# A change to a kernel

A Trainium2 kernel in raw Bass. Each change is traced through the code before it is run; then its result is given, and at the end why.

## The inputs

From the reference program:

~~~python
kernel_name = 'mk_dlrm_tower_d1_rec_r8_317a8e'
~~~

The reference program's inputs, by name, type and shape:

~~~text
r_dense_features: float32 [512, 128]
ids: int32 [512, 26]
tbl_0: float32 [12500, 128]
tbl_1: float32 [1250, 128]
tbl_2: float32 [1000, 128]
tbl_3: float32 [1250, 128]
tbl_4: float32 [1000, 128]
tbl_5: float32 [1000, 128]
tbl_6: float32 [12500, 128]
tbl_7: float32 [125000, 128]
tbl_8: float32 [1000, 128]
tbl_9: float32 [12500, 128]
tbl_10: float32 [12500, 128]
tbl_11: float32 [1250, 128]
tbl_12: float32 [1250, 128]
tbl_13: float32 [1000, 128]
tbl_14: float32 [1000, 128]
tbl_15: float32 [12500, 128]
tbl_16: float32 [1000, 128]
tbl_17: float32 [1250, 128]
tbl_18: float32 [1000, 128]
tbl_19: float32 [12500, 128]
tbl_20: float32 [12500, 128]
tbl_21: float32 [12500, 128]
tbl_22: float32 [1000, 128]
tbl_23: float32 [1000, 128]
tbl_24: float32 [1250, 128]
tbl_25: float32 [1000, 128]
W_top1: float32 [607, 512]
b_top1: float32 [512]
W_top2: float32 [512, 256]
b_top2: float32 [256]
W_top3: float32 [256, 1]
~~~

## The kernel

This version passes the check below.

~~~python
import concourse.bass as bass
from concourse import mybir
from contextlib import ExitStack
import numpy as np
BATCH, FEATURES, DIM = 512, 27, 128
TABLES = FEATURES - 1
HIDDEN1, HIDDEN2 = 512, 256
TILE = 128
TILES = BATCH // TILE
QUAD = 32
GROUP = 4
GROUPS = [list(range(g, min(g + GROUP, FEATURES))) for g in range(0, FEATURES, GROUP)]
RECTS = [(1, 0, 14, 14, 13), (1, 0, 7, 7, 7), (1, 14, 7, 21, 6), (3, 0, 3, 3, 4), (3, 0, 2, 1, 2), (3, 3, 3, 4, 3), (1, 21, 5, 22, 5)]
STEP = 7
ROWS = sum(r[0] * r[2] * r[4] for r in RECTS)
KT = [(k, min(128, ROWS - k)) for k in range(0, ROWS, 128)]
def dlrm(nc, dense, ids, tables, w1, b1, w2, b2, w3, out):
    fp32 = mybir.dt.float32
    ALU = mybir.AluOpType
    ACT = mybir.ActivationFunctionType
    H1 = HIDDEN1 // 128
    H2 = HIDDEN2 // 128
    NK = len(KT) + 2
    ctx = ExitStack()
    with ctx:
        sb = lambda n, s, d=fp32: ctx.enter_context(nc.sbuf_tensor(n, s, d))
        pb = lambda n, s, d=fp32: ctx.enter_context(nc.psum_tensor(n, s, d))
        sem = lambda n: ctx.enter_context(nc.semaphore(n))
        ids_sb = sb("ids_sb", [128, TILES, TABLES], mybir.dt.int32)
        rows = sb("rows", [128, TILES, FEATURES, DIM])
        ident = sb("ident", [128, 128])
        ones = sb("ones", [128, 128])
        xT = sb("xT", [128, TILE, QUAD])
        dT = sb("dT", [128, TILE])
        gT = sb("gT", [128, FEATURES, QUAD])
        zc = sb("zc", [128, ROWS])
        zT = sb("zT", [128, len(KT), TILE])
        w1_sb = sb("w1_sb", [128, NK, HIDDEN1])
        wd = sb("wd", [128, HIDDEN1])
        w2_sb = sb("w2_sb", [128, H1, HIDDEN2])
        w3_sb = sb("w3_sb", [128, H2])
        b1_sb = sb("b1_sb", [128, H1])
        b2_sb = sb("b2_sb", [128, H2])
        h1 = sb("h1", [128, H1, TILE])
        h2 = sb("h2", [128, H2, TILE])
        y = sb("y", [1, TILES, TILE])
        pX = [pb(f"pX{i}", [128, GROUP, 128]) for i in range(2)]
        pG = pb("pG", [128, 2, 512])
        pZ = pb("pZ", [128, len(KT), TILE])
        pH = pb("pH", [128, H1, TILE])
        pH2 = pb("pH2", [128, H2, TILE])
        pY = pb("pY", [1, TILE])
        s_ids = sem("s_ids"); s_dense = sem("s_dense"); s_w = sem("s_w"); s_cst = sem("s_cst")
        s_rows = [[sem(f"s_rows{t}_{g}") for g in range(len(GROUPS))] for t in range(TILES)]
        s_tp = sem("s_tp"); s_xa = sem("s_xa"); s_xd = sem("s_xd"); s_pad = sem("s_pad")
        s_gram = sem("s_gram"); s_gt = sem("s_gt"); s_zp = sem("s_zp"); s_zc = sem("s_zc")
        s_h1p = sem("s_h1p"); s_h1 = sem("s_h1"); s_h2p = sem("s_h2p"); s_h2 = sem("s_h2")
        s_yp = sem("s_yp"); s_y = sem("s_y"); s_out = sem("s_out"); s_wd = sem("s_wd"); s_id = sem("s_id")
        s_gtd = sem("s_gtd")
        NG = len(GROUPS)
        def gT_rect(n, f0, nf, g0, ng):
            a = gT[:, f0:f0 + nf, g0:g0 + ng]
            p, fa, ga = a.ap
            return bass.AP(a.tensor, a.offset, [p, [STEP * (QUAD + 1), n], fa, ga])
        block = ctx.enter_context(nc.Block())
        @block.sync
        def _(sp):
            sp.dma_start(ids_sb[:], ids.rearrange("(p t) f -> p t f", t=TILES)).then_inc(s_ids, 16)
            sp.dma_start(rows[:, :, 0, :], dense.rearrange("(p t) d -> p t d", t=TILES)).then_inc(s_dense, 16)
            sp.dma_start(w1_sb[:], w1).then_inc(s_w, 16)
            sp.dma_start(w2_sb[:], w2.rearrange("(k p) n -> p k n", p=128)).then_inc(s_w, 16)
            with nc.allow_non_contiguous_dma(reason="small"):
                sp.dma_start(w3_sb[:], w3.rearrange("(k p) o -> p (k o)", p=128)).then_inc(s_w, 16)
                sp.dma_start(b1_sb[:], b1.rearrange("(k p) -> p k", p=128)).then_inc(s_w, 16)
                sp.dma_start(b2_sb[:], b2.rearrange("(k p) -> p k", p=128)).then_inc(s_w, 16)
            sp.wait_ge(s_y, TILES)
            sp.dma_start(out.rearrange("(p t) o -> o t p", t=TILES), y[:]).then_inc(s_out, 16) if False else None
            with nc.allow_non_contiguous_dma(reason="small"):
                sp.dma_start(out.rearrange("(p t) o -> o t p", t=TILES), y[:]).then_inc(s_out, 16)
            sp.wait_ge(s_out, 16)
        @block.gpsimd
        def _(pool):
            pool.memset(ones[:], 1.0).then_inc(s_cst, 1)
            pool.wait_ge(s_cst, 1)
            pool.affine_select(out=ident[:], in_=ones[:], compare_op=ALU.is_equal, fill=0.0, base=0,
                               pattern=[[-1, 128]], channel_multiplier=1).then_inc(s_id, 1)
            pool.wait_ge(s_ids, 16)
            for t in range(TILES):
                for g, group in enumerate(GROUPS):
                    for f in group:
                        if f:
                            pool.indirect_dma_start(
                                out=rows[:, t, f, :], out_offset=None, in_=tables[f - 1],
                                in_offset=bass.IndirectOffsetOnAxis(ap=ids_sb[:, t, f - 1:f], axis=0)).then_inc(s_rows[t][g], 16)
        @block.vector
        def _(dve):
            dve.memset(xT[:, :, FEATURES:QUAD], 0.0).then_inc(s_pad, 1)
            dve.wait_ge(s_w, 80)
            nc.vector.tensor_add(wd[:], w1_sb[:, NK - 2, :], w1_sb[:, NK - 1, :]).then_inc(s_wd, 1)
            for t in range(TILES):
                for g, group in enumerate(GROUPS):
                    if g % 2 == 1:
                        dve.wait_ge(s_tp, NG * t + g + 1)
                        if t:
                            dve.wait_ge(s_gram, t)
                        n = len(group)
                        nc.vector.tensor_copy(xT[:, :, group[0]:group[0] + n], pX[g % 2][:, 0:n, :].rearrange("p f b -> p b f")).then_inc(s_xd, 1)
                    else:
                        pass
                dve.wait_ge(s_gram, t + 1)
                if t:
                    dve.wait_ge(s_zp, t)
                nc.vector.transpose(gT[:], pG[:, :, 0:16 * FEATURES].rearrange("p h (m g) -> p g h m", g=FEATURES)).then_inc(s_gtd, 1)
                dve.wait_ge(s_gtd, t + 1)
                at = 0
                for n, f0, nf, g0, ng in RECTS:
                    size = nf * ng
                    src = gT_rect(n, f0, nf, g0, ng)
                    last = nc.vector.tensor_copy(zc[:, at:at + n * size].rearrange("p (n f g) -> p n f g", n=n, g=ng), src)
                    at += n * size
                last.then_inc(s_gt, 1)
        @block.scalar
        def _(act):
            for t in range(TILES):
                for g, group in enumerate(GROUPS):
                    if g % 2 == 0:
                        act.wait_ge(s_tp, NG * t + g + 1)
                        if t:
                            act.wait_ge(s_gram, t)
                        n = len(group)
                        nc.scalar.copy(xT[:, :, group[0]:group[0] + n], pX[g % 2][:, 0:n, :].rearrange("p f b -> p b f")).then_inc(s_xa, 1)
                        if g == 0:
                            if t:
                                act.wait_ge(s_h1p, t)
                            nc.scalar.copy(dT[:], pX[0][:, 0, :]).then_inc(s_xa, 1)
                act.wait_ge(s_zp, t + 1)
                for j, (_, k) in enumerate(KT):
                    nc.scalar.copy(zT[0:k, j, :], pZ[0:k, j, :]).then_inc(s_zc, 1)
                act.wait_ge(s_h1p, t + 1)
                for n in range(H1):
                    nc.scalar.activation(h1[:, n, :], pH[:, n, :], ACT.Relu, bias=b1_sb[:, n:n + 1]).then_inc(s_h1, 1)
                act.wait_ge(s_h2p, t + 1)
                for n in range(H2):
                    nc.scalar.activation(h2[:, n, :], pH2[:, n, :], ACT.Relu, bias=b2_sb[:, n:n + 1]).then_inc(s_h2, 1)
                act.wait_ge(s_yp, t + 1)
                nc.scalar.copy(y[:, t, :], pY[:]).then_inc(s_y, 1)
        @block.tensor
        def _(pe):
            pe.wait_ge(s_id, 1)
            pe.wait_ge(s_dense, 16)
            for t in range(TILES):
                for g, group in enumerate(GROUPS):
                    pe.wait_ge(s_rows[t][g], 16 * sum(1 for f in group if f))
                    if g % 2 == 0 and (t or g):
                        pe.wait_ge(s_xa, 5 * t + (g // 2 + 1 if g else 0))
                    if g % 2 == 1 and (t or g > 1):
                        pe.wait_ge(s_xd, 3 * t + g // 2)
                    for i, f in enumerate(group):
                        last = nc.tensor.transpose(pX[g % 2][:, i, :], rows[:, t, f, :], ident[:])
                    last.then_inc(s_tp, 1)
                pe.wait_ge(s_xa, (t + 1) * 5)
                pe.wait_ge(s_xd, (t + 1) * 3)
                if t == 0:
                    pe.wait_ge(s_pad, 1)
                if t:
                    pe.wait_ge(s_gt, t)
                for m in range(QUAD):
                    for s in range(4):
                        b = QUAD * s + m
                        c = (m % 16) * FEATURES
                        last = nc.tensor.matmul(pG[QUAD * s:QUAD * s + QUAD, m // 16, c:c + FEATURES], xT[:, b, :], xT[:, b, 0:FEATURES], start=True, stop=True)
                last.then_inc(s_gram, 1)
                pe.wait_ge(s_gt, t + 1)
                if t:
                    pe.wait_ge(s_zc, 3 * t)
                for j, (a, k) in enumerate(KT):
                    last = nc.tensor.transpose(pZ[0:k, j, :], zc[:, a:a + k], ident[:])
                last.then_inc(s_zp, 1)
                if t == 0:
                    pe.wait_ge(s_wd, 1)
                    pe.wait_ge(s_w, 80)
                pe.wait_ge(s_zc, 3 * (t + 1))
                if t:
                    pe.wait_ge(s_h1, H1 * t)
                for n in range(H1):
                    c = slice(n * 128, n * 128 + 128)
                    nc.tensor.matmul(pH[:, n, :], wd[:, c], dT[:], start=True, stop=False)
                    for j, (_, k) in enumerate(KT):
                        last = nc.tensor.matmul(pH[:, n, :], w1_sb[0:k, j, c], zT[0:k, j, :], start=False, stop=j == len(KT) - 1)
                last.then_inc(s_h1p, 1)
                pe.wait_ge(s_h1, H1 * (t + 1))
                if t:
                    pe.wait_ge(s_h2, H2 * t)
                for n in range(H2):
                    for k in range(H1):
                        last = nc.tensor.matmul(pH2[:, n, :], w2_sb[:, k, n * 128:n * 128 + 128], h1[:, k, :], start=k == 0, stop=k == H1 - 1)
                last.then_inc(s_h2p, 1)
                pe.wait_ge(s_h2, H2 * (t + 1))
                if t:
                    pe.wait_ge(s_y, t)
                for k in range(H2):
                    last = nc.tensor.matmul(pY[:], w3_sb[:, k:k + 1], h2[:, k, :], start=k == 0, stop=k == H2 - 1)
                last.then_inc(s_yp, 1)
def lay_w1(w):
    laid = np.zeros((128 * len(KT), HIDDEN1), w.dtype)
    first = [DIM]
    for f in range(FEATURES):
        first.append(first[f] + FEATURES - 1 - f)
    at = 0
    for n, f0, nf, g0, ng in RECTS:
        for k in range(n):
            for f in range(f0 + k * STEP, f0 + k * STEP + nf):
                for g in range(g0 + k * STEP, g0 + k * STEP + ng):
                    if f < g:
                        laid[at] = w[first[f] + g - f - 1]
                    at += 1
    row = first[-1]
    laid = np.concatenate([laid.reshape(len(KT), 128, HIDDEN1).transpose(1, 0, 2), np.zeros((128, 2, HIDDEN1), w.dtype)], 1)
    laid[:, -2] = w[0:DIM]
    laid[:, -1] = w[row:row + DIM]
    return laid
def kernel(**inputs):
    import concourse.bacc as bacc
    from concourse.bass_utils import run_bass_kernel_spmd
    nc = bacc.Bacc("TRN2", target_bir_lowering=False, num_devices=1)
    arrays = {n: np.ascontiguousarray(a) for n, a in inputs.items()}
    arrays["W_top1"] = lay_w1(arrays["W_top1"])
    ap = {n: nc.dram_tensor(n, a.shape, mybir.dt.from_np(a.dtype), kind="ExternalInput").ap() for n, a in arrays.items()}
    out = nc.dram_tensor("y_out", (BATCH, 1), mybir.dt.float32, kind="ExternalOutput").ap()
    dlrm(nc, ap["r_dense_features"], ap["ids"], [ap[f"tbl_{i}"] for i in range(TABLES)], ap["W_top1"], ap["b_top1"],
         ap["W_top2"], ap["b_top2"], ap["W_top3"], out)
    r = run_bass_kernel_spmd(nc, [arrays], core_ids=[0])
    return r.results[0]["y_out"]
~~~

## The check

Each version is built for the chip and then run in the instruction-level simulator with its race detector on. The run must end, and the outputs must be finite and agree with the reference within bounds. A version can fail by a data race, a semaphore race, a deadlock, NaN or inf, wrong values, a read of memory that it has not written, or a refusal by the build. The simulator fills memory that was never written with NaN and refuses most reads of bytes that still belong to an earlier tile.

## Change 1, to the kernel above

~~~diff
--- before.py
+++ after.py
@@ -2,41 +2,70 @@
 from concourse import mybir
 from contextlib import ExitStack
 import numpy as np
-BATCH, FEATURES, DIM = 512, 27, 128
-TABLES = FEATURES - 1
+BATCH, DIM = 512, 128
+TABLES = 26
+SLOTS = TABLES + 1
 HIDDEN1, HIDDEN2 = 512, 256
 TILE = 128
 TILES = BATCH // TILE
 QUAD = 32
-GROUP = 4
-GROUPS = [list(range(g, min(g + GROUP, FEATURES))) for g in range(0, FEATURES, GROUP)]
-RECTS = [(1, 0, 14, 14, 13), (1, 0, 7, 7, 7), (1, 14, 7, 21, 6), (3, 0, 3, 3, 4), (3, 0, 2, 1, 2), (3, 3, 3, 4, 3), (1, 21, 5, 22, 5)]
+HALF = BATCH // 2
+SMALL, CHUNKS = 1000, 8
+SMALL_P = SMALL // CHUNKS
+ONEHOT = [2, 4, 5, 8, 13, 14]
+GATHERED = [i for i in range(TABLES) if i not in ONEHOT]
+SLOT_FEATURE = [0] + [i + 1 for i in GATHERED] + [i + 1 for i in ONEHOT]
+FIRST_ONEHOT = 1 + len(GATHERED)
+GROUPS = [list(range(s, min(s + 4, FIRST_ONEHOT))) for s in range(0, FIRST_ONEHOT, 4)]
 STEP = 7
-ROWS = sum(r[0] * r[2] * r[4] for r in RECTS)
-KT = [(k, min(128, ROWS - k)) for k in range(0, ROWS, 128)]
-def dlrm(nc, dense, ids, tables, w1, b1, w2, b2, w3, out):
-    fp32 = mybir.dt.float32
+RECTS = [(1, 0, 14, 14, 13), (1, 0, 7, 7, 7), (1, 14, 7, 21, 6), (3, 0, 3, 3, 4), (3, 0, 2, 1, 2),
+         (3, 3, 3, 4, 3), (1, 21, 5, 22, 5)]
+PACKED = sum(r[0] * r[2] * r[4] for r in RECTS)
+KTILES = [(k, min(128, PACKED - k)) for k in range(0, PACKED, 128)]
+NKT = len(KTILES)
+def schedule():
+    n = len(ONEHOT)
+    order = [("oh", 0), ("tp", 0, 0), ("oh", 1), ("tp", 0, 1), ("oh", 2), ("oh", 3), ("tp", 0, 2), ("oh", 4),
+             ("tp", 0, 3), ("oh", 5), ("tp", 0, 4), ("tp", 0, 5), ("gram", 0)]
+    order += [("tp", 1, 0), ("oh", n), ("zt", 0), ("tp", 1, 1), ("l1", 0), ("oh", n + 1), ("tp", 1, 2), ("l2", 0), ("l3", 0),
+              ("oh", n + 2), ("tp", 1, 3), ("oh", n + 3), ("tp", 1, 4), ("tp", 1, 5), ("gram", 1)]
+    order += [("tp", 2, 0), ("zt", 1), ("tp", 2, 1), ("l1", 1), ("oh", n + 4), ("tp", 2, 2), ("l2", 1), ("oh", n + 5), ("l3", 1),
+              ("tp", 2, 3), ("tp", 2, 4), ("tp", 2, 5), ("gram", 2)]
+    order += [("tp", 3, 0), ("zt", 2), ("tp", 3, 1), ("l1", 2), ("tp", 3, 2), ("l2", 2), ("l3", 2),
+              ("tp", 3, 3), ("tp", 3, 4), ("tp", 3, 5), ("gram", 3), ("zt", 3), ("l1", 3), ("l2", 3), ("l3", 3)]
+    return order
+SCHEDULE = schedule()
+def dlrm(nc, dense, ids, ids_small, tables, w1, b1, w2, b2, w3, out):
+    fp32, fp32r, i32 = mybir.dt.float32, mybir.dt.float32r, mybir.dt.int32
     ALU = mybir.AluOpType
     ACT = mybir.ActivationFunctionType
     H1 = HIDDEN1 // 128
     H2 = HIDDEN2 // 128
-    NK = len(KT) + 2
+    NO = len(ONEHOT)
+    NG = len(GROUPS)
     ctx = ExitStack()
     with ctx:
         sb = lambda n, s, d=fp32: ctx.enter_context(nc.sbuf_tensor(n, s, d))
         pb = lambda n, s, d=fp32: ctx.enter_context(nc.psum_tensor(n, s, d))
         sem = lambda n: ctx.enter_context(nc.semaphore(n))
-        ids_sb = sb("ids_sb", [128, TILES, TABLES], mybir.dt.int32)
-        rows = sb("rows", [128, TILES, FEATURES, DIM])
+        ids_sb = sb("ids_sb", [128, TILES, TABLES], i32)
+        idb = sb("idb", [SMALL_P, NO, BATCH], i32)
+        rowid = sb("rowid", [128, CHUNKS])
+        rows = sb("rows", [128, 2, FIRST_ONEHOT, DIM])
+        dense_sb = sb("dense_sb", [128, TILES, DIM])
+        raw = sb("raw", [SMALL_P, 2, CHUNKS * DIM])
+        cut = sb("cut", [SMALL_P, 2, CHUNKS * DIM])
+        high = sb("high", [SMALL_P, NO, CHUNKS * DIM], fp32r)
+        low = sb("low", [SMALL_P, NO, CHUNKS * DIM], fp32r)
+        hot = sb("hot", [SMALL_P, 2, CHUNKS, HALF], fp32r)
         ident = sb("ident", [128, 128])
         ones = sb("ones", [128, 128])
-        xT = sb("xT", [128, TILE, QUAD])
-        dT = sb("dT", [128, TILE])
-        gT = sb("gT", [128, FEATURES, QUAD])
-        zc = sb("zc", [128, ROWS])
-        zT = sb("zT", [128, len(KT), TILE])
-        w1_sb = sb("w1_sb", [128, NK, HIDDEN1])
-        wd = sb("wd", [128, HIDDEN1])
+        xT = sb("xT", [128, BATCH, SLOTS])
+        dT = sb("dT", [128, 2, TILE])
+        gT = sb("gT", [128, SLOTS, QUAD])
+        zc = sb("zc", [128, PACKED])
+        zT = sb("zT", [128, NKT, TILE])
+        w1_sb = sb("w1_sb", [128, NKT + 2, HIDDEN1])
         w2_sb = sb("w2_sb", [128, H1, HIDDEN2])
         w3_sb = sb("w3_sb", [128, H2])
         b1_sb = sb("b1_sb", [128, H1])
@@ -44,190 +73,283 @@
         h1 = sb("h1", [128, H1, TILE])
         h2 = sb("h2", [128, H2, TILE])
         y = sb("y", [1, TILES, TILE])
-        pX = [pb(f"pX{i}", [128, GROUP, 128]) for i in range(2)]
+        pX = pb("pX", [128, 2, 4, 128])
         pG = pb("pG", [128, 2, 512])
-        pZ = pb("pZ", [128, len(KT), TILE])
+        pZ = pb("pZ", [128, 4, TILE])
         pH = pb("pH", [128, H1, TILE])
-        pH2 = pb("pH2", [128, H2, TILE])
-        pY = pb("pY", [1, TILE])
-        s_ids = sem("s_ids"); s_dense = sem("s_dense"); s_w = sem("s_w"); s_cst = sem("s_cst")
-        s_rows = [[sem(f"s_rows{t}_{g}") for g in range(len(GROUPS))] for t in range(TILES)]
-        s_tp = sem("s_tp"); s_xa = sem("s_xa"); s_xd = sem("s_xd"); s_pad = sem("s_pad")
-        s_gram = sem("s_gram"); s_gt = sem("s_gt"); s_zp = sem("s_zp"); s_zc = sem("s_zc")
-        s_h1p = sem("s_h1p"); s_h1 = sem("s_h1"); s_h2p = sem("s_h2p"); s_h2 = sem("s_h2")
-        s_yp = sem("s_yp"); s_y = sem("s_y"); s_out = sem("s_out"); s_wd = sem("s_wd"); s_id = sem("s_id")
-        s_gtd = sem("s_gtd")
-        NG = len(GROUPS)
-        def gT_rect(n, f0, nf, g0, ng):
-            a = gT[:, f0:f0 + nf, g0:g0 + ng]
-            p, fa, ga = a.ap
-            return bass.AP(a.tensor, a.offset, [p, [STEP * (QUAD + 1), n], fa, ga])
+        pH2 = pb("pH2", [128, 512])
+        pO = pb("pO", [128, 2, HALF])
+        h2_ps = pH2[:, 0:H2 * TILE].rearrange("p (n b) -> p n b", n=H2)
+        y_ps = pH2[0:1, H2 * TILE:H2 * TILE + TILE]
+        s_ids = sem("ids_loaded"); s_idb = sem("ids_small_loaded"); s_dense = sem("dense_loaded")
+        s_w = sem("weights_loaded"); s_tbl = [sem(f"table_loaded{k}") for k in range(NO)]
+        s_rows = [[sem(f"rows_gathered{t}_{g}") for g in range(NG)] for t in range(2)]
+        s_ones = sem("ones_set"); s_const = sem("constants_set"); s_pg = sem("gram_psum_cleared")
+        s_cut = sem("table_cut"); s_low = sem("low_ready"); s_high = sem("high_ready"); s_hot = sem("hot_ready")
+        s_oh = sem("lookup_done"); s_ohx = sem("lookup_copied")
+        s_tp = sem("rows_turned"); s_xa = sem("turned_copied_by_act"); s_xd = sem("turned_copied_by_dve")
+        s_gram = sem("gram_done"); s_gt = sem("gram_turned"); s_zc = sem("pairs_packed")
+        s_zp = sem("pairs_turned"); s_zt = sem("pairs_copied"); s_wd = sem("dense_weights_added")
+        s_h1p = sem("layer1_done"); s_h1 = sem("layer1_relu"); s_h2p = sem("layer2_done"); s_h2 = sem("layer2_relu")
+        s_yp = sem("layer3_done"); s_y = sem("y_copied"); s_out = sem("out_stored")
+        def rect_of(copies, a0, na, b0, nb):
+            one = gT[:, a0:a0 + na, b0:b0 + nb]
+            p, a, b = one.ap
+            return bass.AP(one.tensor, one.offset, [p, [STEP * (QUAD + 1), copies], a, b])
         block = ctx.enter_context(nc.Block())
         @block.sync
         def _(sp):
             sp.dma_start(ids_sb[:], ids.rearrange("(p t) f -> p t f", t=TILES)).then_inc(s_ids, 16)
-            sp.dma_start(rows[:, :, 0, :], dense.rearrange("(p t) d -> p t d", t=TILES)).then_inc(s_dense, 16)
-            sp.dma_start(w1_sb[:], w1).then_inc(s_w, 16)
-            sp.dma_start(w2_sb[:], w2.rearrange("(k p) n -> p k n", p=128)).then_inc(s_w, 16)
-            with nc.allow_non_contiguous_dma(reason="small"):
+            for k in range(NO):
+                if k == 2:
+                    sp.dma_start(dense_sb[:], dense.rearrange("(p t) d -> p t d", t=TILES)).then_inc(s_dense, 16)
+                if k >= 2:
+                    sp.wait_ge(s_low, k - 1)
+                sp.dma_start(raw[:, k % 2, :], tables[ONEHOT[k]].rearrange("(p c) d -> p (c d)", c=CHUNKS)).then_inc(s_tbl[k], 16)
+            with nc.allow_non_contiguous_dma(reason="a column, or biases by output row: a few hundred elements"):
+                sp.dma_start(w1_sb[:], w1).then_inc(s_w, 16)
+                sp.dma_start(w2_sb[:], w2.rearrange("(k p) n -> p k n", p=128)).then_inc(s_w, 16)
                 sp.dma_start(w3_sb[:], w3.rearrange("(k p) o -> p (k o)", p=128)).then_inc(s_w, 16)
                 sp.dma_start(b1_sb[:], b1.rearrange("(k p) -> p k", p=128)).then_inc(s_w, 16)
                 sp.dma_start(b2_sb[:], b2.rearrange("(k p) -> p k", p=128)).then_inc(s_w, 16)
-            sp.wait_ge(s_y, TILES)
-            sp.dma_start(out.rearrange("(p t) o -> o t p", t=TILES), y[:]).then_inc(s_out, 16) if False else None
-            with nc.allow_non_contiguous_dma(reason="small"):
+                sp.wait_ge(s_y, TILES)
                 sp.dma_start(out.rearrange("(p t) o -> o t p", t=TILES), y[:]).then_inc(s_out, 16)
             sp.wait_ge(s_out, 16)
         @block.gpsimd
         def _(pool):
-            pool.memset(ones[:], 1.0).then_inc(s_cst, 1)
-            pool.wait_ge(s_cst, 1)
+            pool.iota(rowid[:], pattern=[[1, CHUNKS]], base=0, channel_multiplier=CHUNKS,
+                      allow_small_or_imprecise_dtypes=True).then_inc(s_const, 1)
+            pool.memset(ones[:], 1.0).then_inc(s_ones, 1)
+            pool.wait_ge(s_ones, 1)
             pool.affine_select(out=ident[:], in_=ones[:], compare_op=ALU.is_equal, fill=0.0, base=0,
-                               pattern=[[-1, 128]], channel_multiplier=1).then_inc(s_id, 1)
+                               pattern=[[-1, 128]], channel_multiplier=1).then_inc(s_const, 1)
             pool.wait_ge(s_ids, 16)
             for t in range(TILES):
                 for g, group in enumerate(GROUPS):
-                    for f in group:
-                        if f:
+                    if t >= 2:
+                        pool.wait_ge(s_tp, NG * (t - 2) + g + 1)
+                    for s in group:
+                        if s:
+                            i = GATHERED[s - 1]
                             pool.indirect_dma_start(
-                                out=rows[:, t, f, :], out_offset=None, in_=tables[f - 1],
-                                in_offset=bass.IndirectOffsetOnAxis(ap=ids_sb[:, t, f - 1:f], axis=0)).then_inc(s_rows[t][g], 16)
+                                out=rows[:, t % 2, s, :], out_offset=None, in_=tables[i],
+                                in_offset=bass.IndirectOffsetOnAxis(ap=ids_sb[:, t, i:i + 1], axis=0)).then_inc(s_rows[t % 2][g], 16)
         @block.vector
         def _(dve):
-            dve.memset(xT[:, :, FEATURES:QUAD], 0.0).then_inc(s_pad, 1)
-            dve.wait_ge(s_w, 80)
-            nc.vector.tensor_add(wd[:], w1_sb[:, NK - 2, :], w1_sb[:, NK - 1, :]).then_inc(s_wd, 1)
-            for t in range(TILES):
-                for g, group in enumerate(GROUPS):
-                    if g % 2 == 1:
-                        dve.wait_ge(s_tp, NG * t + g + 1)
-                        if t:
-                            dve.wait_ge(s_gram, t)
-                        n = len(group)
-                        nc.vector.tensor_copy(xT[:, :, group[0]:group[0] + n], pX[g % 2][:, 0:n, :].rearrange("p f b -> p b f")).then_inc(s_xd, 1)
-                    else:
-                        pass
-                dve.wait_ge(s_gram, t + 1)
-                if t:
-                    dve.wait_ge(s_zp, t)
-                nc.vector.transpose(gT[:], pG[:, :, 0:16 * FEATURES].rearrange("p h (m g) -> p g h m", g=FEATURES)).then_inc(s_gtd, 1)
-                dve.wait_ge(s_gtd, t + 1)
-                at = 0
-                for n, f0, nf, g0, ng in RECTS:
-                    size = nf * ng
-                    src = gT_rect(n, f0, nf, g0, ng)
-                    last = nc.vector.tensor_copy(zc[:, at:at + n * size].rearrange("p (n f g) -> p n f g", n=n, g=ng), src)
-                    at += n * size
-                last.then_inc(s_gt, 1)
+            def split(k):
+                dve.wait_ge(s_tbl[k], 16)
+                if k >= 2:
+                    dve.wait_ge(s_high, k - 1)
+                nc.vector.tensor_scalar(cut[:, k % 2, :].bitcast(i32), raw[:, k % 2, :].bitcast(i32), -4096, None,
+                                        ALU.bitwise_and).then_inc(s_cut, 1)
+                dve.wait_ge(s_cut, k + 1)
+                nc.vector.tensor_sub(low[:, k, :], raw[:, k % 2, :], cut[:, k % 2, :]).then_inc(s_low, 1)
+            def one_hot(j):
+                h, k = divmod(j, NO)
+                if j == 0:
+                    dve.wait_ge(s_const, 2)
+                    dve.wait_ge(s_idb, 16)
+                if j >= 2:
+                    dve.wait_ge(s_oh, j - 1)
+                for c in range(CHUNKS):
+                    last = nc.vector.tensor_scalar(hot[:, j % 2, c, :], idb[:, k, h * HALF:(h + 1) * HALF],
+                                                   rowid[0:SMALL_P, c:c + 1], None, ALU.is_equal)
+                last.then_inc(s_hot, 1)
+            nc.vector.memset(pG[:], 0.0).then_inc(s_pg, 1)
+            for k in range(2):
+                split(k)
+                one_hot(k)
+            for step in SCHEDULE:
+                if step[0] == "oh":
+                    j = step[1] + 2
+                    if j < NO:
+                        split(j)
+                    if j < 2 * NO:
+                        one_hot(j)
+                if step[0] == "tp" and step[2] % 2 == 1:
+                    t, g = step[1:]
+                    n = len(GROUPS[g])
+                    dve.wait_ge(s_tp, NG * t + g + 1)
+                    nc.vector.tensor_copy(xT[:, t * TILE:(t + 1) * TILE, GROUPS[g][0]:GROUPS[g][0] + n],
+                                          pX[:, 1, 0:n, :].rearrange("p f b -> p b f")).then_inc(s_xd, 1)
+                if step[0] == "gram":
+                    t = step[1]
+                    if t == 0:
+                        dve.wait_ge(s_w, 80)
+                        nc.vector.tensor_add(w1_sb[:, NKT, :], w1_sb[:, NKT, :], w1_sb[:, NKT + 1, :]).then_inc(s_wd, 1)
+                    dve.wait_ge(s_gram, t + 1)
+                    if t:
+                        dve.wait_ge(s_zp, t)
+                        dve.wait_ge(s_zc, t)
+                    nc.vector.transpose(gT[:], pG[:, :, 0:16 * SLOTS].rearrange("p h (m g) -> p g h m", g=SLOTS)).then_inc(s_gt, 1)
+                    dve.wait_ge(s_gt, t + 1)
+                    at = 0
+                    for rect in RECTS:
+                        copies, _, na, _, nb = rect
+                        size = copies * na * nb
+                        last = nc.vector.tensor_copy(zc[:, at:at + size].rearrange("p (n a b) -> p n a b", n=copies, b=nb),
+                                                     rect_of(*rect))
+                        at += size
+                    last.then_inc(s_zc, 1)
         @block.scalar
         def _(act):
-            for t in range(TILES):
-                for g, group in enumerate(GROUPS):
-                    if g % 2 == 0:
-                        act.wait_ge(s_tp, NG * t + g + 1)
-                        if t:
-                            act.wait_ge(s_gram, t)
-                        n = len(group)
-                        nc.scalar.copy(xT[:, :, group[0]:group[0] + n], pX[g % 2][:, 0:n, :].rearrange("p f b -> p b f")).then_inc(s_xa, 1)
-                        if g == 0:
-                            if t:
-                                act.wait_ge(s_h1p, t)
-                            nc.scalar.copy(dT[:], pX[0][:, 0, :]).then_inc(s_xa, 1)
-                act.wait_ge(s_zp, t + 1)
-                for j, (_, k) in enumerate(KT):
-                    nc.scalar.copy(zT[0:k, j, :], pZ[0:k, j, :]).then_inc(s_zc, 1)
-                act.wait_ge(s_h1p, t + 1)
-                for n in range(H1):
-                    nc.scalar.activation(h1[:, n, :], pH[:, n, :], ACT.Relu, bias=b1_sb[:, n:n + 1]).then_inc(s_h1, 1)
-                act.wait_ge(s_h2p, t + 1)
-                for n in range(H2):
-                    nc.scalar.activation(h2[:, n, :], pH2[:, n, :], ACT.Relu, bias=b2_sb[:, n:n + 1]).then_inc(s_h2, 1)
-                act.wait_ge(s_yp, t + 1)
-                nc.scalar.copy(y[:, t, :], pY[:]).then_inc(s_y, 1)
+            act.dma_start(idb[:], ids_small.rearrange("(o k) b -> o k b", o=1).to_broadcast([SMALL_P, NO, BATCH])).then_inc(s_idb, 16)
+            def high_part(k):
+                act.wait_ge(s_cut, k + 1)
+                nc.scalar.copy(high[:, k, :], cut[:, k % 2, :]).then_inc(s_high, 1)
+            high_part(0)
+            high_part(1)
+            for step in SCHEDULE:
+                if step[0] == "oh":
+                    j = step[1]
+                    h, k = divmod(j, NO)
+                    act.wait_ge(s_oh, j + 1)
+                    nc.scalar.copy(xT[:, h * HALF:(h + 1) * HALF, FIRST_ONEHOT + k], pO[:, j % 2, :]).then_inc(s_ohx, 1)
+                    if j + 2 < NO:
+                        high_part(j + 2)
+                if step[0] == "tp" and step[2] % 2 == 0:
+                    t, g = step[1:]
+                    n = len(GROUPS[g])
+                    act.wait_ge(s_tp, NG * t + g + 1)
+                    nc.scalar.copy(xT[:, t * TILE:(t + 1) * TILE, GROUPS[g][0]:GROUPS[g][0] + n],
+                                   pX[:, 0, 0:n, :].rearrange("p f b -> p b f")).then_inc(s_xa, 1)
+                    if g == 0:
+                        if t >= 2:
+                            act.wait_ge(s_h1p, t - 1)
+                        nc.scalar.copy(dT[:, t % 2, :], pX[:, 0, 0, :]).then_inc(s_xa, 1)
+                if step[0] == "zt":
+                    t = step[1]
+                    act.wait_ge(s_zp, t + 1)
+                    if t:
+                        act.wait_ge(s_h1p, t)
+                    for j, (_, k) in enumerate(KTILES):
+                        nc.scalar.copy(zT[0:k, j, :], pZ[0:k, j, :]).then_inc(s_zt, 1)
+                if step[0] == "l1":
+                    t = step[1]
+                    act.wait_ge(s_h1p, t + 1)
+                    if t:
+                        act.wait_ge(s_h2p, t)
+                    else:
+                        act.wait_ge(s_w, 80)
+                    for n in range(H1):
+                        nc.scalar.activation(h1[:, n, :], pH[:, n, :], ACT.Relu, bias=b1_sb[:, n:n + 1]).then_inc(s_h1, 1)
+                if step[0] == "l2":
+                    t = step[1]
+                    act.wait_ge(s_h2p, t + 1)
+                    if t:
+                        act.wait_ge(s_yp, t)
+                    for n in range(H2):
+                        nc.scalar.activation(h2[:, n, :], h2_ps[:, n, :], ACT.Relu, bias=b2_sb[:, n:n + 1]).then_inc(s_h2, 1)
+                if step[0] == "l3":
+                    t = step[1]
+                    act.wait_ge(s_yp, t + 1)
+                    nc.scalar.copy(y[:, t, :], y_ps).then_inc(s_y, 1)
         @block.tensor
         def _(pe):
-            pe.wait_ge(s_id, 1)
-            pe.wait_ge(s_dense, 16)
-            for t in range(TILES):
-                for g, group in enumerate(GROUPS):
-                    pe.wait_ge(s_rows[t][g], 16 * sum(1 for f in group if f))
-                    if g % 2 == 0 and (t or g):
-                        pe.wait_ge(s_xa, 5 * t + (g // 2 + 1 if g else 0))
-                    if g % 2 == 1 and (t or g > 1):
-                        pe.wait_ge(s_xd, 3 * t + g // 2)
-                    for i, f in enumerate(group):
-                        last = nc.tensor.transpose(pX[g % 2][:, i, :], rows[:, t, f, :], ident[:])
-                    last.then_inc(s_tp, 1)
-                pe.wait_ge(s_xa, (t + 1) * 5)
-                pe.wait_ge(s_xd, (t + 1) * 3)
+            def lookup(j):
+                h, k = divmod(j, NO)
+                pe.wait_ge(s_hot, j + 1)
+                if h == 0:
+                    pe.wait_ge(s_low, k + 1)
+                    pe.wait_ge(s_high, k + 1)
+                if j >= 2:
+                    pe.wait_ge(s_ohx, j - 1)
+                for part in (high, low):
+                    for c in range(CHUNKS):
+                        last = nc.tensor.matmul(pO[:, j % 2, :], part[:, k, c * DIM:(c + 1) * DIM], hot[:, j % 2, c, :],
+                                                start=part is high and c == 0, stop=part is low and c == CHUNKS - 1)
+                last.then_inc(s_oh, 1)
+            def turn_rows(t, g):
+                pe.wait_ge(s_rows[t % 2][g], 16 * sum(1 for s in GROUPS[g] if s) * (t // 2 + 1))
+                if g % 2 == 0 and (t or g):
+                    pe.wait_ge(s_xa, 4 * t + (0, 0, 2, 0, 3)[g])
+                if g % 2 == 1 and (t or g > 1):
+                    pe.wait_ge(s_xd, 3 * t + g // 2)
+                for i, s in enumerate(GROUPS[g]):
+                    src = rows[:, t % 2, s, :] if s else dense_sb[:, t, :]
+                    last = nc.tensor.transpose(pX[:, g % 2, i, :], src, ident[:])
+                last.then_inc(s_tp, 1)
+            def gram(t):
+                pe.wait_ge(s_xa, 4 * (t + 1))
+                pe.wait_ge(s_xd, 3 * (t + 1))
+                if t % 2 == 0:
+                    pe.wait_ge(s_ohx, NO * (t // 2 + 1))
                 if t == 0:
-                    pe.wait_ge(s_pad, 1)
-                if t:
+                    pe.wait_ge(s_pg, 1)
+                else:
                     pe.wait_ge(s_gt, t)
                 for m in range(QUAD):
-                    for s in range(4):
-                        b = QUAD * s + m
-                        c = (m % 16) * FEATURES
-                        last = nc.tensor.matmul(pG[QUAD * s:QUAD * s + QUAD, m // 16, c:c + FEATURES], xT[:, b, :], xT[:, b, 0:FEATURES], start=True, stop=True)
+                    for q in range(4):
+                        x = xT[:, t * TILE + QUAD * q + m, :]
+                        c = (m % 16) * SLOTS
+                        last = nc.tensor.matmul(pG[QUAD * q:QUAD * q + SLOTS, m // 16, c:c + SLOTS], x, x, start=True, stop=True)
                 last.then_inc(s_gram, 1)
-                pe.wait_ge(s_gt, t + 1)
+            def turn_pairs(t):
+                pe.wait_ge(s_zc, t + 1)
                 if t:
-                    pe.wait_ge(s_zc, 3 * t)
-                for j, (a, k) in enumerate(KT):
+                    pe.wait_ge(s_zt, NKT * t)
+                for j, (a, k) in enumerate(KTILES):
                     last = nc.tensor.transpose(pZ[0:k, j, :], zc[:, a:a + k], ident[:])
                 last.then_inc(s_zp, 1)
+            def layer1(t):
                 if t == 0:
                     pe.wait_ge(s_wd, 1)
                     pe.wait_ge(s_w, 80)
-                pe.wait_ge(s_zc, 3 * (t + 1))
-                if t:
+                else:
                     pe.wait_ge(s_h1, H1 * t)
                 for n in range(H1):
                     c = slice(n * 128, n * 128 + 128)
-                    nc.tensor.matmul(pH[:, n, :], wd[:, c], dT[:], start=True, stop=False)
-                    for j, (_, k) in enumerate(KT):
-                        last = nc.tensor.matmul(pH[:, n, :], w1_sb[0:k, j, c], zT[0:k, j, :], start=False, stop=j == len(KT) - 1)
+                    nc.tensor.matmul(pH[:, n, :], w1_sb[:, NKT, c], dT[:, t % 2, :], start=True, stop=False)
+                    if n == 0:
+                        pe.wait_ge(s_zt, NKT * (t + 1))
+                    for j, (_, k) in enumerate(KTILES):
+                        last = nc.tensor.matmul(pH[:, n, :], w1_sb[0:k, j, c], zT[0:k, j, :], start=False, stop=j == NKT - 1)
                 last.then_inc(s_h1p, 1)
+            def layer2(t):
                 pe.wait_ge(s_h1, H1 * (t + 1))
                 if t:
-                    pe.wait_ge(s_h2, H2 * t)
+                    pe.wait_ge(s_y, t)
                 for n in range(H2):
                     for k in range(H1):
-                        last = nc.tensor.matmul(pH2[:, n, :], w2_sb[:, k, n * 128:n * 128 + 128], h1[:, k, :], start=k == 0, stop=k == H1 - 1)
+                        last = nc.tensor.matmul(h2_ps[:, n, :], w2_sb[:, k, n * 128:n * 128 + 128], h1[:, k, :], start=k == 0, stop=k == H1 - 1)
                 last.then_inc(s_h2p, 1)
+            def layer3(t):
                 pe.wait_ge(s_h2, H2 * (t + 1))
-                if t:
-                    pe.wait_ge(s_y, t)
                 for k in range(H2):
-                    last = nc.tensor.matmul(pY[:], w3_sb[:, k:k + 1], h2[:, k, :], start=k == 0, stop=k == H2 - 1)
+                    last = nc.tensor.matmul(y_ps, w3_sb[:, k:k + 1], h2[:, k, :], start=k == 0, stop=k == H2 - 1)
                 last.then_inc(s_yp, 1)
-def lay_w1(w):
-    laid = np.zeros((128 * len(KT), HIDDEN1), w.dtype)
+            pe.wait_ge(s_const, 2)
+            pe.wait_ge(s_dense, 16)
+            for step in SCHEDULE:
+                {"oh": lookup, "tp": turn_rows, "gram": gram, "zt": turn_pairs, "l1": layer1, "l2": layer2,
+                 "l3": layer3}[step[0]](*step[1:])
+def laid_w1(w):
     first = [DIM]
-    for f in range(FEATURES):
-        first.append(first[f] + FEATURES - 1 - f)
+    for f in range(SLOTS):
+        first.append(first[f] + SLOTS - 1 - f)
+    laid = np.zeros((128 * NKT, HIDDEN1), w.dtype)
     at = 0
-    for n, f0, nf, g0, ng in RECTS:
-        for k in range(n):
-            for f in range(f0 + k * STEP, f0 + k * STEP + nf):
-                for g in range(g0 + k * STEP, g0 + k * STEP + ng):
-                    if f < g:
+    for copies, a0, na, b0, nb in RECTS:
+        for k in range(copies):
+            for a in range(a0 + k * STEP, a0 + k * STEP + na):
+                for b in range(b0 + k * STEP, b0 + k * STEP + nb):
+                    if a < b:
+                        f, g = sorted((SLOT_FEATURE[a], SLOT_FEATURE[b]))
                         laid[at] = w[first[f] + g - f - 1]
                     at += 1
-    row = first[-1]
-    laid = np.concatenate([laid.reshape(len(KT), 128, HIDDEN1).transpose(1, 0, 2), np.zeros((128, 2, HIDDEN1), w.dtype)], 1)
-    laid[:, -2] = w[0:DIM]
-    laid[:, -1] = w[row:row + DIM]
-    return laid
+    laid = np.concatenate([laid, w[0:DIM], w[first[-1]:first[-1] + DIM]])
+    return np.ascontiguousarray(laid.reshape(NKT + 2, 128, HIDDEN1).transpose(1, 0, 2))
 def kernel(**inputs):
     import concourse.bacc as bacc
     from concourse.bass_utils import run_bass_kernel_spmd
     nc = bacc.Bacc("TRN2", target_bir_lowering=False, num_devices=1)
     arrays = {n: np.ascontiguousarray(a) for n, a in inputs.items()}
-    arrays["W_top1"] = lay_w1(arrays["W_top1"])
+    arrays["W_top1"] = laid_w1(arrays["W_top1"])
+    arrays["ids_small"] = np.ascontiguousarray(
+        arrays["ids"][:, ONEHOT].reshape(TILE, TILES, len(ONEHOT)).transpose(2, 1, 0).reshape(len(ONEHOT), BATCH))
     ap = {n: nc.dram_tensor(n, a.shape, mybir.dt.from_np(a.dtype), kind="ExternalInput").ap() for n, a in arrays.items()}
     out = nc.dram_tensor("y_out", (BATCH, 1), mybir.dt.float32, kind="ExternalOutput").ap()
-    dlrm(nc, ap["r_dense_features"], ap["ids"], [ap[f"tbl_{i}"] for i in range(TABLES)], ap["W_top1"], ap["b_top1"],
-         ap["W_top2"], ap["b_top2"], ap["W_top3"], out)
+    dlrm(nc, ap["r_dense_features"], ap["ids"], ap["ids_small"], [ap[f"tbl_{i}"] for i in range(TABLES)], ap["W_top1"],
+         ap["b_top1"], ap["W_top2"], ap["b_top2"], ap["W_top3"], out)
     r = run_bass_kernel_spmd(nc, [arrays], core_ids=[0])
     return r.results[0]["y_out"]
~~~

### Trace

1. The hunks, in order.
- Constants: 27 features become 27 slots. Slot 0 is dense, slots 1..20 are gathered, slots 21..26 are looked up by one-hot matmul. `SCHEDULE` orders the steps.
- SBUF: new `idb`, `rowid`, `dense_sb`, `raw`, `cut`, `high`, `low`, `hot`; `rows` has two slots, `xT` holds the batch, `dT` has two slots; `wd` goes.
- PSUM: `pX` becomes one tensor, `pZ` has four tiles, `pO` is new, and `y_ps` shares a bank with `h2_ps`.
- Semaphores are renamed. `s_gt` now marks the transpose and `s_zc` the packing.
- SP loads tables and weights; Pool adds `iota` and slot reuse; DVE adds `split`, `one_hot` and a `pG` memset; ACT adds `high_part` and lookup copies; PE follows `SCHEDULE`.
- The host lays out W1 and `ids_small`.

2. Space. `PACKED` = 182+49+42+36+12+27+25 = 373, so three K tiles (128, 128, 117). Per partition: ids 416, idb 12288, rowid 32, rows 21504, dense 2048, raw and cut 16384, high and low 49152, hot 16384, ident and ones 1024, xT 55296, dT 1024, gT 3456, zc 1492, zT 1536, w1 10240, w2 4096, small weights 32, h1 2048, h2 1024, y 2048. The total is 201524 bytes, against about 212992 usable. PSUM banks: 2+2+1+1+1+1 = 8. Both fit.

3. Does the lookup select the right sample? Table row 8p+c sits at partition p, chunk c; `iota` with `channel_multiplier=CHUNKS` gives the same 8p+c. `reshape(TILE, TILES, ...).transpose(2, 1, 0)` puts sample 4p+t at t*128+p, the order of `xT`. Half h covers t = 2h and 2h+1. With one match among 1000 rows, the sixteen matmuls sum `high` + `low` of that row. Indices agree.

4. Are the operands legal? `cut` is written through an int32 view with mask -4096, clearing twelve low bits; `low` holds the exact remainder. The Trainium skill (DVE scalar operands) says raw-bit mode passes bits and takes an immediate as a raw pattern; how the builder encodes -4096 is not printed. `high`, `low` and `hot` are written as fp32r, and both matmul operands are fp32r. K is 125, M 128, N 256. The Pool touches no PSUM. No visible rule is broken.

5. `raw` and `cut` reuse. For k=2, SP waits `s_low` 1, so sub(0) has read `raw[:,0]` and `cut[:,0]`; DVE waits that DMA and `s_high` 1 before writing `cut[:,0]` again. For k=5 the waits are `s_low` 4 and `s_high` 4. `hot` slot j%2 waits `s_oh` j-1, which means lookup j-2 has finished. Ordered.

6. `rows` reuse. There are 6 groups: five of four slots and one with slot 20. Group 0 gathers three rows, so the PE wait is 48 for t=0 and 96 for t=2. Gather (2,0) waits `s_tp` 1, so transposes (0,0) have ended and the earlier wait has passed; (3,5) waits 6+5+1 = 12. No increment of t=2 can meet a wait of t=0.

7. `pX` counts. ACT gives four increments per t: g0, dT, g2, g4. PE waits 4t before g0, 4t+2 before g2 (dT copied too) and 4t+3 before g4. DVE gives three; PE waits 3t, 3t+1, 3t+2 before g1, g3, g5. Each parity is one whole bank, so ACT and DVE stay in different banks. `dT` for t=2 waits `s_h1p` 1, after layer1(0). Closed.

8. Does gram read unwritten slots? Slots 0..20 come under `s_xa` 4(t+1) and `s_xd` 3(t+1); slots 21..26 under `s_ohx` 6 at t=0 and 12 at t=2. `xT` is never reused. M falls to 27, leaving partitions 27..31 of each quadrant unwritten by PE while the transpose reads all 128; `nc.vector.memset(pG[:], 0.0)` wrote them, and gram(0) waits `s_pg`. For t>0, `s_gt` t says the transpose has read `pG`. Finite.

9. `gT` and `zc`. Transpose t waits `s_zc` t for old copies and `s_zp` t for readers of `zc`; the copies wait `s_gt` t+1. The rectangles match the passing kernel's, and `laid_w1` maps slots to sorted features with the same running row order. The dense rows are the last two K tiles, and the in-place add in `w1_sb[:, NKT, :]` precedes `s_wd`.

10. Dense tail. `zT` t waits `s_h1p` t; layer1 waits `s_zt` 3(t+1) before its pair matmuls. h1 waits `s_h2p` t, h2 waits `s_yp` t. In the shared `pH2` bank, layer2(t) waits `s_y` t and layer3 waits `s_h2` 2(t+1), so PE and ACT never meet there. A `start` in layer3 clears only bits of finished groups, not data.

11. Deadlock? Lookup(0) needs hot 1, low 1, high 1 and dense; all precede any wait on it. DVE at oh 0 runs split(2), waiting `s_high` 1, then one_hot(2), waiting `s_oh` 1. ACT copies oh 0, then high_part(2) waits cut 3, which DVE makes without needing that copy. PE lookup(3) waits hot 4, high 4 and `s_ohx` 2; one_hot(3) needs only `s_oh` 2. Middle: one_hot(8) at oh 6 waits `s_oh` 7, and lookup(6) needs hot 7, made at oh 5. Last: lookup(11) needs hot 12, made at oh 9, after `s_oh` 10. Weights are issued after `s_low` 4, before DVE waits for 80. No cycle.

12. `pO` is one bank holding both halves: 2*256*4 = 2048 bytes. Lookup(j) waits `s_ohx` j-1, the copy of j-2 only. So ACT may copy `pO[:,0]` for j=2 while PE writes `pO[:,1]` for j=3; the two steps are adjacent in `SCHEDULE`. Bytes are disjoint, and `start` clears bits only over a finished group, so values hold. The Trainium skill (PSUM) says a TensorE write and a ScalarE read of one bank × quadrant at once collide even on disjoint columns. Can timing save it? Lookup(3) also waits hot 4, eight DVE comparisons after `s_oh` 2, and DVE may finish them before or after lookup(2). No semaphore orders copy 2 before lookup(3). This exposure stays open; whether the checker counts banks rather than bytes is not shown.

13. Weighing. Space, counts, first writes, indices and waits close; byte-level accesses are ordered throughout. The one live fault is the same-bank overlap in `pO`, possible on some schedules and not certain. The riskiest new access by bytes is the reuse of `pO[:, j % 2]`, closed by `pe.wait_ge(s_ohx, j - 1)`. The forecast leans to a pass, with a PSUM bank conflict as the alternative.

Verdict before the run: it passes the check (chance of passing: 66 in 100).

### Result

The version failed with a data race.

~~~text
PsumBankConflict: PSUM bank conflict (core 0): PE WRITE(pO) and the earlier Activation READ(pO) both use PSUM bank 7, partitions 0-31, and nothing orders them: the earlier instruction is Activation instruction #4 and engine PE is only synchronized with Activation instructions through #3.
Prior Instruction I-550 : ACT TensorCopy wait:S[lookup_done]>=1 out=[dt.float32@xT_set+21:[[13824, 128], [27, 256]]] in=[dt.float32@pO_set:[[512, 128], [1, 256]]]  update:S[lookup_copied]++1
Current Instruction I-708 :  PE Matmult wait:S[high_ready]>=2 out=[dt.float32@pO_set+256:[[512, 128], [1, 256]]] in=[dt.float32r@hot_set+2048:[[4096, 125], [1, 256]], dt.float32r@high_set+1024:[[6144, 125], [1, 128]]] start_tensor_calc=True stop_tensor_calc=False tile_size=(128, 128) tile_position=(0, 0) 
~~~

## Trying a fix

Step 12 found it. The message's I-550 is the copy of `pO[:, 0]` in `lookup_done` >= 1, I-708 the first matmul of lookup(1); `pO` is bank 7. Under `if j >= 2`, lookup(1) has no `s_ohx` wait. With all eight banks taken, each lookup must wait for copy j-1.

~~~diff
--- before.py
+++ after.py
@@ -253,6 +253,6 @@
                     pe.wait_ge(s_low, k + 1)
                     pe.wait_ge(s_high, k + 1)
-                if j >= 2:
-                    pe.wait_ge(s_ohx, j - 1)
+                if j:
+                    pe.wait_ge(s_ohx, j)
                 for part in (high, low):
                     for c in range(CHUNKS):
~~~

Every copy out of `pO` now ends before the next lookup writes the bank. The new risk is a cycle: copy j-1 waits lookup j-1, and ACT's `high_part(j)` before it needs `split(j)`, which DVE reaches after `s_oh` j-2; none needs lookup j. Counts stay exact and space is unchanged. The `pX`, `pG`, `pZ`, `pH` and `pH2` reuses already wait for their readers, so what remains is a hidden fault in values or operands. Chance of passing: 87 in 100.

The patched version passed the check.

The passing run confirms that the `pO` conflict is gone and that the added wait brings no deadlock; the patched version was not run on a chip. The patch cures the fault: the new wait puts copy j-1 before lookup j, as the shared bank requires. It gives up the overlap of a copy with the next lookup, so the second half of `pO` no longer buys any. No other bank shows the slip.

## Why change 1 failed

The Trainium skill's PSUM page decides it: a TensorE write and a ScalarE read of one bank and quadrant must be ordered, even on disjoint columns. Before the change each `pX` buffer filled its own bank, and `s_xa` or `s_xd` held its next write behind its copies. By that page a chip that overlapped the two would raise `PSUM_COLLISION` and may return wrong data; whether the two overlap on a chip was not tested.

The trace in hindsight. Step 13 went wrong: it said that "waits close", and it weighed the overlap as "possible on some schedules and not certain". Step 12 had found the same-bank exposure in `pO` and cited the right rule, then left open whether banks are counted, and step 13 leaned to a pass. The missing order is itself the fault, whatever the timing.

In step 12, "Lookup(j) waits `s_ohx` j-1" comes to no wait at all for j=1. The step examined j=2 and j=3, although j=0 and j=1 is the earlier and barer pair: nothing on PE up to lookup(1) depends on copy 0. Tracing the first two trips would have shown it. The wait in the patched version orders both pairs.

Step 11 misplaces one count: hot 7 is made by `one_hot(6)` at oh 4, not at oh 5. The conclusion of no cycle stands.

To carry over. When two of PE, ACT and DVE use parts of one 2 KiB PSUM bank in the same quadrant, look for semaphores, directly or through a chain, that order each access of one engine against those of the other, starting with the second trip. Disjoint columns do not replace that order, and its absence is the failure.
